# A change to a kernel

A Trainium2 kernel in raw Bass. Each change is traced through the code before it is run; then its result is given, and at the end why.

## The inputs

The reference program's inputs, by name, type and shape:

~~~text
x: float32 [2, 256, 256]
ctx_1024: float32 [2, 4096, 256]
mask_1x1xSxS2_if1: int32 [1, 1, 256, 4096]
mask_SxS2_ff0: float32 [256, 4096]
L0_xattn_Wq: float32 [256, 256]
L0_xattn_bq: float32 [256]
L0_xattn_Wk: float32 [256, 256]
L0_xattn_bk: float32 [256]
L0_xattn_Wv: float32 [256, 256]
L0_xattn_bv: float32 [256]
L0_xattn_Wo: float32 [256, 256]
L0_xattn_bo: float32 [256]
L0_attn_norm_w: float32 [256]
L0_attn_in_w: float32 [1024, 256]
L0_attn_in_b: float32 [1024]
L0_attn_dwa_k: float32 [512, 1, 4]
L0_attn_dwa_b: float32 [512]
L0_attn_A: float32 [512, 16]
L0_attn_Bm: float32 [16, 512]
L0_attn_sym_k: float32 [512, 1, 9]
L0_attn_sym_b: float32 [512]
L0_attn_pw_w: float32 [512, 512]
L0_attn_pw_b: float32 [512]
L0_attn_ha_w: float32 [256, 512]
L0_attn_ha_b: float32 [256]
L0_attn_hb_w: float32 [256, 512]
L0_attn_hb_b: float32 [256]
L0_attn_fuse_w: float32 [512, 512]
L0_attn_fuse_b: float32 [512]
L0_attn_out_w: float32 [256, 512]
L0_attn_out_b: float32 [256]
L0_ffn_ln1_g: float32 [256]
L0_ffn_ln1_b: float32 [256]
L0_ffn_w1: float32 [1024, 256]
L0_ffn_b1: float32 [1024]
L0_ffn_ln2_g: float32 [1024]
L0_ffn_ln2_b: float32 [1024]
L0_ffn_w2: float32 [256, 1024]
L0_ffn_b2: float32 [256]
L1_xattn_Wq: float32 [256, 256]
L1_xattn_bq: float32 [256]
L1_xattn_Wk: float32 [256, 256]
L1_xattn_bk: float32 [256]
L1_xattn_Wv: float32 [256, 256]
L1_xattn_bv: float32 [256]
L1_attn_Wq: float32 [256, 1024]
L1_attn_Wk: float32 [256, 1024]
L1_attn_Wv: float32 [256, 1024]
L1_attn_Wo: float32 [1024, 256]
L1_ffn_expert_embeddings: float32 [8, 256]
L1_ffn_first_linear: float32 [8, 512, 256]
L1_ffn_second_linear: float32 [8, 256, 512]
~~~

## The kernel

This version passes the check below. Parts that the changes do not touch are left out, as marked.

~~~python
from contextlib import ExitStack
import numpy as np
import concourse.bass as bass
from concourse import mybir
F32 = mybir.dt.float32
BF16 = mybir.dt.bfloat16
I32 = mybir.dt.int32
ALU = mybir.AluOpType
ACT = mybir.ActivationFunctionType
AX = mybir.AxisListType
P = 128
B, S, S2, D = 2, 256, 4096, 256
T = B * S
# ... lines 14 to 20 left out
CH = 512
# ... lines 22 to 33 left out
PAD = S + 8
FF = 1024
FT = FF // P
HM, DM = 16, 64
HALF = HM * DM // 2
# ... lines 39 to 44 left out
CONSTS = {"upper": P, "slots": CAP, "experts": E, "cos": 2 * DM, "sin": 2 * DM, "causal": 2 * S}
# ... lines 46 to 55 left out
def build(nc, t):
    ctx = ExitStack()
    with ctx:
        arena = ctx.enter_context(nc.sbuf_tensor("arena", [P, 53120], F32))
        psum = ctx.enter_context(nc.psum_tensor("psum", [P, 8, 512], F32))
# ... lines 61 to 70 left out
        MASKB = b16(33296, 8192).rearrange("p (t n) -> p t n", t=2)
# ... lines 72 to 143 left out
        UH = f32(26624, 4096).rearrange("p (t f) -> p t f", t=TT)
# ... lines 145 to 152 left out
        PT1 = f32(38912, 4096)
        WQ1 = f32(43536, 512).rearrange("p (c f) -> p c f", c=CT)
        WK1 = f32(44048, 512).rearrange("p (c f) -> p c f", c=CT)
        WV1 = f32(44560, 512).rearrange("p (c f) -> p c f", c=CT)
        HTE = f32(45072, 1024).rearrange("p (c n) -> p c n", c=CT)
        AO = f32(46096, 1024).rearrange("p (t c) -> p t c", t=TT)
        HLE = CTXN
        WQKV = [f32(16384 + 2048 * i, 2048).rearrange("p (c f) -> p c f", c=CT) for i in range(3)]
        WOM = f32(22528, 2048).rearrange("p (k f) -> p k f", k=8)
        KTM = f32(24576, 4096).rearrange("p (t f) -> p t f", t=TT)
        QTM = f32(28672, 4096).rearrange("p (t f) -> p t f", t=TT)
        VTM = QTM
        QT = f32(32768, 4096).rearrange("p (k n) -> p k n", k=8)
        OT = QT
        KT = f32(36864, 4096).rearrange("p (k n) -> p k n", k=8)
        PM = [f32(at, 512).rearrange("p (t n) -> p t n", t=2) for at in (40960, 41472, 46096, 46608)]
        PTM = [f32(at, 512) for at in (41984, 42496, 45072, 45584)]
        HEAD_SCORES = [psum[:, bank, :] for bank in (0, 1, 6, 7)]
        VALUE_BANKS = (2, 3, 4, 5, 7)
        T2 = [f32(45072 + 512 * i, 512).rearrange("p (h d) -> p h d", h=8) for i in range(2)]
        HTF = f32(43536, 1024).rearrange("p (c n) -> p c n", c=CT)
        def causal_head(n):
            return n % HM < 8
        def keys(n, qt):
            return P if causal_head(n) and qt == 0 else S
        CONST = f32(47120, N_CONSTS)
        def const(name):
            return CONST[:, CONST_AT[name]:CONST_AT[name] + CONSTS[name]]
        W1E = f32(0, 8192).rearrange("p (c e i) -> p c e i", c=CT, e=E)
        W2E = f32(8192, 8192).rearrange("p (t e h) -> p t e h", t=IT, e=E)
        EMB = f32(44560, 16).rearrange("p (c e) -> p c e", c=CT)
        SEL = f32(24576, 2048).rearrange("p (t e s) -> p t e s", t=TT, e=E)
        SELW = f32(26624, 2048).rearrange("p (t e s) -> p t e s", t=TT, e=E)
        SELT = f32(28672, 2048).rearrange("p (k n) -> p k n", k=4)
        XG = f32(30720, 1024).rearrange("p (c n) -> p c n", c=CT)
        INTER = f32(31744, 2048).rearrange("p (t n) -> p t n", t=IT)
        OE = f32(33792, 1024).rearrange("p (k c) -> p k c", k=4)
# ... lines 190 to 208 left out
        FSUM = f32(at, 64); at += 64
        FRI = f32(at, 64); at += 64
# ... lines 211 to 258 left out
        pv_done = sem("pv_done")
        pv_copied = sem("pv_copied")
        pv_turned = sem("pv_turned")
        norm_step = sem("norm_step")
        v_staged = sem("v_staged")
        out_stored = sem("out_stored")
        SIGNALS = """
            aw_loaded bm_loaded raw_loaded mix_loaded rows_loaded wo_loaded bv1_loaded l1w_loaded
            ctxt_loaded0 ctxt_loaded1 ctxk_loaded0 ctxk_loaded1 mask1_loaded0 mask1_loaded1
            qkv_loaded wom_loaded const_loaded emb_loaded w1e_loaded w2e_loaded
            w_summed w_total w_quantised
            b_out x_ready
            c_padded c_in c_in_copied c_a_weights c_conv_b c_sigmoid c_silu c_a c_a_copied
            c_habm c_habm_copied c_ha c_ha_copied c_hbpw c_hbpw_copied c_hb c_hb_copied c_fuse c_gated c_out
            d_quant d_turned d_turned_copied d_up d_hidden d_gelu d_means d_centred d_gained d_quant2 d_turned2
            d_turned2_copied d_down
# ... lines 275 to 281 stand in the diff
        on = {name: sem(name) for name in SIGNALS}
        def by_part_of(ap):
            return ap.rearrange("(c p) n -> p c n", p=P)
        block = ctx.enter_context(nc.Block())
        @block.sync
        def _(sp):
            sp.dma_start(X, t["x"].rearrange("(t p) c -> p t c", p=P)).then_inc(x_loaded, 16)
            sp.dma_start(COLT, t["cols"]).then_inc(cols_loaded, 16)
            sp.dma_start(AW, t["A"].rearrange("(t p) s -> p t s", p=P)).then_inc(on["aw_loaded"], 16)
            sp.dma_start(BV, t["rows"][:, ROW_AT["bv"]:ROW_AT["bv"] + 256].broadcast_to((P, 256)))\
              .then_inc(cols_loaded, 16)
            sp.dma_start(WQ, t["wqT"].rearrange("(c p) f -> p c f", p=P)).then_inc(wq_loaded, 16)
            sp.dma_start(WK, t["wkT"].rearrange("(c p) f -> p c f", p=P)).then_inc(wkv_loaded, 16)
            sp.dma_start(WV, t["wvT"].rearrange("(c p) f -> p c f", p=P)).then_inc(wkv_loaded, 16)
            def load_ctx(b, ch, slot):
                sp.dma_start(CTX[slot], t["ctxT"][b].rearrange("(c p) n -> p c n", p=P)
# ... lines 298 to 403 left out
            def load_mask(n):
                unit, half = n // 2, n % 2
                if n >= 2:
                    sp.wait_ge(on["e_masked"], 4 * (n - 1))
                qt = unit % 2
                load(MRING[half], t["mask1"][qt * P:(qt + 1) * P, half * 2048:(half + 1) * 2048],
# ... lines 410 to 436 left out
        def _(pool):
# ... lines 438 to 488 left out
            nc.gpsimd.memset(VAL[:, :, :, S + 4:PAD], 0.0).then_inc(on["c_padded"], 1)
            pool.wait_ge(on["c_padded"], 2)
            nc.gpsimd.memset(AWK, 0.0).then_inc(on["c_a_weights"], 1)
            nc.gpsimd.memset(ABIAS, 0.0).then_inc(on["c_a_weights"], 1)
            pool.wait_ge(on["c_a_weights"], 2)
            pool.wait_ge(on["aw_loaded"], 16)
            for m in range(IT):
                for k in range(TAPS_A):
                    nc.gpsimd.tensor_scalar(AWK[:, m, k, 0:DS], AW[:, m, :], col("dwa_k", TAPS_A * m + k), None,
                                            ALU.mult).then_inc(on["c_a_weights"], 1)
            for i in range(1, TT):
                pool.wait_ge(on["d_centred"], i)
                nc.gpsimd.tensor_tensor(UH[:, i, :], UH[:, i, :], row("g2"), ALU.mult).then_inc(on["d_gained"], 1)
            for piece in range(16):
                pool.wait_ge(on["f_rope_part"], 3 * (piece + 1))
                i, half = piece % 8 // 2, piece % 2
# ... lines 505 to 511 stand in the diff
        @block.scalar
        def _(act):
            act.wait_ge(ln_var, 1)
            nc.scalar.activation(SD[:, 0:4], SD[:, 4:8], ACT.Sqrt).then_inc(ln_sd, 1)
            for c in range(CT):
                act.wait_ge(ht_psum, c + 1)
                nc.scalar.activation(HT[:, c, :], psum[:, 6 + c, :], ACT.Copy).then_inc(ht_ready, 1)
            def copy_k(piece, f, reuse):
                act.wait_ge(k_psum, piece + 1)
                act.wait_ge(k_stored[f], reuse)
                bias = COLT[:, COL_AT["bk"] + f:COL_AT["bk"] + f + 1]
                nc.scalar.activation(K32[f], psum[:, f, :], ACT.Identity, bias=bias).then_inc(k_copied, 1)
                nc.scalar.activation(KPT[f][:, 0, :], psum[:, f, :], ACT.Identity, bias=bias).then_inc(k_copied, 1)
            def middle_part(piece, f):
                act.wait_ge(k_rest, piece + 1)
                nc.scalar.activation(KPT[f][:, 1, :], K32[f], ACT.Copy).then_inc(k_middle, 1)
            def v_tile(done, kc, bank):
                act.wait_ge(v_psum, done + 1)
                nc.scalar.activation(V[:, bass.ds(kc, 1), :, 0:DH],
                                     psum[:, bank, 0:256].rearrange("p (o h d) -> p o h d", o=1, h=H),
                                     ACT.Copy).then_inc(v_copied, 1)
# ... lines 533 to 548 left out
            def stack_max(gg, pair):
                b, j = gg // GPB, G * (gg % GPB) + 2 * pair
                act.wait_ge(m_turned, 2 * gg + pair + 1)
                nc.scalar.activation(QST[ROWS:KROWS, j:j + 2, b * S:(b + 1) * S],
                                     PX[ROWS:KROWS, :].rearrange("p (j n) -> p j n", j=2),
                                     ACT.Copy).then_inc(m_stacked, 1)
            for pair in range(2):
                stack_max(0, pair)
            for gg in range(NG):
# ... lines 558 to 579 left out
                nc.scalar.activation(PVS, PV, ACT.Copy).then_inc(pv_copied, 1)
# ... lines 581 to 586 left out
            def copy_turned(dst, scale=None):
                for c in range(CT):
                    act.wait_ge(ht_psum, CT * turns[0] + c + 1)
                    if scale is None:
                        nc.scalar.activation(dst[:, c, :], psum[:, 6 + c, :], ACT.Copy).then_inc(ht_ready, 1)
# ... lines 592 to 595 left out
            def signal(ins, name):
                ins.then_inc(on[name], 1)
# ... lines 598 to 602 left out
            signal(nc.scalar.activation(WHABM, psum[:, 4, 0:256], ACT.Copy), "c_habm_copied")
            act.wait_ge(on["c_padded"], 2)
            for j in range(8):
                act.wait_ge(on["c_in"], j + 1)
                if j < IT:
                    signal(nc.scalar.activation(VAL[:, j, :, 4:S + 4],
                                                psum[:, j, :].rearrange("p (b n) -> p b n", b=B), ACT.Identity,
                                                bias=col("in_b", IT + j)), "c_in_copied")
                else:
                    signal(nc.scalar.activation(GATE[:, j - IT, :], psum[:, j, :], ACT.Sigmoid,
                                                bias=col("in_b", j - IT)), "c_in_copied")
            act.wait_ge(on["c_a"], 1)
            signal(nc.scalar.activation(ABIAS[0:DS, :], psum[0:DS, 1, 0:1], ACT.Copy), "c_a_copied")
            act.wait_ge(on["c_a_copied"], 1)
            act.wait_ge(on["c_a"], 2)
            signal(nc.scalar.activation(AS, psum[:, 0, :], ACT.Identity, bias=ABIAS), "c_a_copied")
            for m in range(2):
                act.wait_ge(on["c_ha"], m + 1)
                signal(nc.scalar.activation(YC[:, m, :], psum[:, 5 + m, :], ACT.Identity,
                                            bias=col("ha_b", m)), "c_ha_copied")
            def sigmoids(pair):
                for m in (2 * pair, 2 * pair + 1):
                    act.wait_ge(on["c_conv_b"], 2 * TAPS_B * pair + 2 * (TAPS_B - 1) + m % 2 + 1)
                    signal(nc.scalar.activation(SB[:, m, :], CB[:, m, :], ACT.Sigmoid), "c_sigmoid")
            sigmoids(0)
            for m in range(IT):
                act.wait_ge(on["c_hbpw"], 2 * (m // 2) + 2)
                signal(nc.scalar.activation(WHBPW[:, m, :], psum[:, 2 + m // 2, m % 2 * 256:(m % 2 + 1) * 256],
                                            ACT.Copy), "c_hbpw_copied")
            act.wait_ge(on["c_hbpw"], IT + 1)
            for m in range(2):
                signal(nc.scalar.activation(HBBIAS[:, m:m + 1], psum[:, 1, 2 + m:3 + m], ACT.Identity,
# ... lines 635 to 637 left out
            for m in range(2):
                act.wait_ge(on["c_hb"], m + 1)
                signal(nc.scalar.activation(YC[:, 2 + m, :], psum[:, m, :], ACT.Identity,
                                            bias=HBBIAS[:, m:m + 1]), "c_hb_copied")
            root()
            for c in range(CT):
                act.wait_ge(on["d_turned"], c + 1)
                signal(nc.scalar.activation(HQT[:, c, :], psum[:, 6 + c, 0:256].bitcast(BF16), ACT.Copy),
                       "d_turned_copied")
            for n in range(8):
                act.wait_ge(on["d_hidden"], n + 1)
                part = UH[:, n // 2, n % 2 * 512:(n % 2 + 1) * 512]
                signal(nc.scalar.activation(part, part, ACT.Gelu), "d_gelu")
            root()
            act.wait_ge(on["d_means"], 1)
            for i in range(1, TT):
                signal(nc.scalar.activation(UH[:, i, :], UH[:, i, :], ACT.Identity, scale=SD[:, 4 + i:5 + i],
                                            bias=NEGM[:, i:i + 1]), "d_centred")
            for i in range(TT):
                act.wait_ge(on["d_turned2"], i + 1)
                signal(nc.scalar.activation(QHT[:, :, i * P:(i + 1) * P],
                                            psum[:, 4 + i, :].bitcast(BF16).rearrange("p (k n) -> p k n", k=FT),
                                            ACT.Copy), "d_turned2_copied")
            root()
            copy_turned(HTE)
            for f in range(CT):
                act.wait_ge(on["e_q"], f + 1)
                signal(nc.scalar.activation(QE[:, f, :], psum[:, f, :], ACT.Identity, bias=col("bq1", f)),
                       "e_q_copied")
            for c in range(CT):
                act.wait_ge(on["e_qc"], c + 1)
                signal(nc.scalar.activation(QC[:, c, :], psum[:, 2 + c, :], ACT.Copy, scale=D ** -0.5),
                       "e_qc_copied")
            for w in range(4):
                act.wait_ge(on["e_bias"], w + 1)
                signal(nc.scalar.activation(PE1[w % 2], PE1[w % 2], ACT.Exp, bias=ENB[:, w:w + 1],
                                            accum_out=ESUM[:, w:w + 1]), "e_exp")
                for n in range(0, 8, 2):
# ... lines 676 to 678 left out
                    signal(nc.scalar.activation(PT1[:, n * 512:(n + 1) * 512], psum[:, 4, :], ACT.Copy),
# ... lines 680 to 683 left out
            for n in range(16):
                act.wait_ge(on["f_turned"], n + 1)
                dst = QT if n < 8 else KT
                signal(nc.scalar.activation(dst[:, n % 8, :], psum[:, n % 8, :], ACT.Copy), "f_turned_copied")
            def head_exps(n):
                act.wait_ge(on["f_bias"], n + 1)
                if n >= 4:
                    act.wait_ge(on["f_pt"], n - 3)
                src = PM[n % 4] if causal_head(n) else HEAD_SCORES[n % 4].rearrange("p (t n) -> p t n", t=2)
                for qt in range(2):
                    seen = keys(n, qt)
                    signal(nc.scalar.activation(PM[n % 4][:, qt, 0:seen], src[:, qt, 0:seen], ACT.Exp, scale=DM ** -0.5,
                                                bias=FNB[:, 2 * n + qt:2 * n + qt + 1],
                                                accum_out=FSUM[:, 2 * n + qt:2 * n + qt + 1]), "f_exp")
            act.wait_ge(on["f_roped"], 16)
            head_exps(0)
            head_exps(1)
            for n in range(8):
# ... lines 702 to 716 stand in the diff
            signal(nc.scalar.activation(R1[3], R1[2], ACT.Exp), "g_logits")
            for c in range(CT):
                act.wait_ge(on["g_xg"], c + 1)
                signal(nc.scalar.activation(XG[:, c, :], psum[:, 2 + c, :], ACT.Copy), "g_xg_copied")
            for m in range(IT):
                act.wait_ge(on["g_up"], m + 1)
                signal(nc.scalar.activation(INTER[:, m, :], psum[:, 4 + m, :], ACT.Relu), "g_up_copied")
            for k in range(4):
                act.wait_ge(on["g_down"], k + 1)
                signal(nc.scalar.activation(OE[:, k, :], psum[:, k, 0:256], ACT.Copy), "g_down_copied")
        @block.vector
        def _(dve):
            dve.wait_ge(x_loaded, 16)
            for i in range(TT):
                nc.vector.bn_stats(BN[:, 6 * i:6 * i + 6], X[:, i, :]).then_inc(ln_step, 1)
# ... lines 732 to 738 left out
            nc.vector.reciprocal(SD[:, 4:8], SD[:, 0:4]).then_inc(ln_step, 1)
            dve.wait_ge(ln_step, 2 * TT + 1)
            for i in range(TT):
                nc.vector.tensor_scalar(HN[:, i, :], X[:, i, :], MV[:, 2 * i:2 * i + 1], SD[:, 4 + i:5 + i],
                                        ALU.subtract, ALU.mult).then_inc(h_ready, 1)
            dve.wait_ge(cols_loaded, 32)
            for f in range(CT):
                n = 4 * f
                dve.wait_ge(q_psum, f + 1)
                nc.vector.tensor_scalar(K32[f], psum[:, f, :], COLT[:, COL_AT["bq"] + f:COL_AT["bq"] + f + 1],
                                        DH ** -0.5, ALU.add, ALU.mult).then_inc(q_split, 1)
# ... lines 750 to 773 left out
            with dve.Fori(0, NCH // 2) as i:
                for f in range(CT):
                    split_k(2 * i + f + NCH, f)
                    part = MASKB[:, f, bass.ds(i * 2 * CH, 2 * CH)]
                    nc.vector.tensor_scalar(part, MASKI[:, f, bass.ds(i * 2 * CH, 2 * CH)], 0.0, MASKED,
                                            ALU.is_equal, ALU.mult).then_inc(mask_step, 1)
                    dve.wait_ge(mask_step, 4 * i + (2 * f + 1))
                    nc.vector.tensor_reduce(MX[1][:, bass.ds(2 * i + f, 1)], part, AX.X, ALU.min).then_inc(mask_step, 1)
# ... lines 782 to 798 left out
            def split_max(gg):
# ... lines 800 to 810 left out
                nc.vector.tensor_scalar(MPART[:, :, 0], M8, -1.0, None, ALU.mult).then_inc(m_step, 1)
                between(1)
                dve.wait_ge(m_step, n + 2)
                nc.vector.scalar_tensor_tensor(out=MR, in0=M8, scalar=-1.0, in1=MPART[:, :, 0],
                                               op0=ALU.mult, op1=ALU.subtract).then_inc(m_step, 1)
# ... lines 816 to 824 left out
            def normalise(gg):
# ... lines 826 to 829 left out
                nc.vector.reciprocal(RINV, turned[:, :, :, DH]).then_inc(norm_step, 1)
                dve.wait_ge(norm_step, n + 1)
                out = CTXN[:, 2 * b:2 * b + 2, G * DH * g:G * DH * (g + 1)].rearrange("p t (j d) -> p t j d", j=G)
                nc.vector.tensor_tensor(out, turned[:, :, :, 0:DH],
                                        RINV.unsqueeze(3).broadcast_to((P, 2, G, DH)), ALU.mult)\
# ... lines 835 to 840 left out
            def mark(ins):
                ins.then_inc(on["step_v"], 1)
                steps[0] += 1
            def done():
                dve.wait_ge(on["step_v"], steps[0])
            def quantise_weights():
# ... lines 847 to 852 left out
                mark(nc.vector.tensor_scalar(WMEAN, psum[:, 4, 0:2], 1.0 / (D * FF), 1e-5, ALU.mult, ALU.max))
                done()
                mark(nc.vector.reciprocal(WSC, WMEAN))
                done()
                for n, (w, tw) in enumerate(((W1RAW, TW1), (W2RAW, TW2))):
                    flat = tw.rearrange("p a b -> p (a b)")
                    signal = on["w_quantised"]
                    nc.vector.tensor_scalar(w, w, WSC[:, n:n + 1], ROUND, ALU.mult, ALU.add).then_inc(signal, 1)
                    dve.wait_ge(signal, 3 * n + 1)
                    nc.vector.tensor_scalar(w, w, ROUND, 1.0, ALU.subtract, ALU.min).then_inc(signal, 1)
                    dve.wait_ge(signal, 3 * n + 2)
                    nc.vector.tensor_scalar(flat, w, -1.0, None, ALU.max).then_inc(signal, 1)
# ... lines 865 to 882 left out
            def root():
                roots[0] += 1
                dve.wait_ge(ln_sd, roots[0])
                mark(nc.vector.reciprocal(SD[:, 4:8], SD[:, 0:4]))
                done()
            def deviation(factor=1.0, eps=1e-5):
                if factor == 1.0:
                    ins = nc.vector.tensor_scalar(SD[:, 4:8], mean[:, :, 1], eps, None, ALU.add)
                else:
                    ins = nc.vector.tensor_scalar(SD[:, 4:8], mean[:, :, 1], factor, eps, ALU.mult, ALU.add)
                ins.then_inc(ln_var, 1)
                root()
            def aggregate(n):
                done()
                for i in range(TT):
                    mark(nc.vector.bn_aggr(MV[:, 2 * i:2 * i + 2], BN[:, 6 * n * i:6 * n * (i + 1)]))
                done()
# ... lines 900 to 908 left out
            def centred(dst, src, i):
                return nc.vector.tensor_scalar(dst[:, i, :], src[:, i, :], MV[:, 2 * i:2 * i + 1],
                                               SD[:, 4 + i:5 + i], ALU.subtract, ALU.mult)
# ... lines 912 to 921 left out
            done()
            for i in range(TT):
                mark(nc.vector.tensor_tensor(X[:, i, :], X[:, i, :], HL[:, i, :], ALU.add))
            def silu(pair):
                for m in (2 * pair, 2 * pair + 1):
                    dve.wait_ge(on["c_sigmoid"], m + 1)
                    nc.vector.tensor_tensor(SB[:, m, :], SB[:, m, :], CB[:, m, :], ALU.mult).then_inc(on["c_silu"], 1)
            for pair in range(2):
                for k in range(TAPS_B):
                    for m in (2 * pair, 2 * pair + 1):
                        tap = col("sym_k", TAPS_B * m + k)
                        src = VAL[:, m, :, 4 + k - LEFT_B:4 + k - LEFT_B + S]
                        out = CB[:, m, :].rearrange("p (b n) -> p b n", b=B)
                        if k == 0:
                            dve.wait_ge(on["c_in_copied"], m + 1)
                            nc.vector.tensor_scalar(out, src, tap, col("sym_b", m), ALU.mult, ALU.add)\
                              .then_inc(on["c_conv_b"], 1)
                        else:
                            dve.wait_ge(on["c_conv_b"], 2 * TAPS_B * pair + 2 * (k - 1) + m % 2 + 1)
                            nc.vector.scalar_tensor_tensor(out=out, in0=src, scalar=tap, in1=out,
                                                           op0=ALU.mult, op1=ALU.add)\
                              .then_inc(on["c_conv_b"], 1)
                    if pair == 1 and k == 2:
                        silu(0)
            silu(1)
            for m in range(IT):
                dve.wait_ge(on["c_fuse"], m + 1)
                nc.vector.scalar_tensor_tensor(out=YG[:, m, :], in0=psum[:, m, :], scalar=col("fuse_b", m),
                                               in1=GATE[:, m, :], op0=ALU.add, op1=ALU.mult)\
# ... lines 951 to 953 left out
            def quantise_scale(src, tiles, per_row):
                mark(nc.vector.tensor_reduce(AMAX[:, tiles], src[:, tiles, :], AX.X, ALU.max,
                                             apply_absolute_value=True))
                done()
                mark(nc.vector.tensor_scalar(AMAX[:, tiles], AMAX[:, tiles], 1e-5, 1.0 / 127.0, ALU.max, ALU.mult))
                done()
                mark(nc.vector.reciprocal(QSC[:, tiles], AMAX[:, tiles]))
                mark(nc.vector.tensor_scalar(OSC[:, tiles], AMAX[:, tiles], per_row, None, ALU.mult))
                done()
            def rounded(src, i):
                return nc.vector.tensor_scalar(src[:, i, :], src[:, i, :], QSC[:, i:i + 1], ROUND, ALU.mult, ALU.add)
            def clipped(dst, src, i):
                return nc.vector.tensor_scalar(dst[:, i, :], src[:, i, :], ROUND, 127.0, ALU.subtract, ALU.min)
            def gained(dst, src, i, g):
                return nc.vector.scalar_tensor_tensor(out=dst[:, i, :], in0=src[:, i, :],
                                                      scalar=MV[:, 2 * i:2 * i + 1], in1=row(g),
                                                      op0=ALU.subtract, op1=ALU.mult)
            def shifted(src, i, b):
                return nc.vector.scalar_tensor_tensor(out=src[:, i, :], in0=src[:, i, :],
                                                      scalar=SD[:, 4 + i:5 + i], in1=row(b),
                                                      op0=ALU.mult, op1=ALU.add)
# ... lines 975 to 978 left out
            done()
            for i in range(TT):
                mark(shifted(HL, i, "b1"))
            done()
# ... lines 983 to 985 left out
            done()
            for i in range(TT):
                mark(clipped(HQ, HL, i))
            done()
            for i in range(TT):
                nc.vector.tensor_scalar(HQ[:, i, :], HQ[:, i, :], -128.0, None, ALU.max).then_inc(on["d_quant"], 1)
            for n in range(8):
                i, half = n // 2, n % 2
                dve.wait_ge(on["d_up"], n + 1)
                nc.vector.scalar_tensor_tensor(out=UH[:, i, half * 512:(half + 1) * 512], in0=psum[:, n, :],
                                               scalar=OSC[:, i:i + 1], in1=row("w1b")[:, half * 512:(half + 1) * 512],
                                               op0=ALU.mult, op1=ALU.add).then_inc(on["d_hidden"], 1)
# ... lines 998 to 1004 left out
            nc.vector.scalar_tensor_tensor(out=NEGM, in0=mean[:, :, 0], scalar=-1.0, in1=SD[:, 4:8],
                                           op0=ALU.mult, op1=ALU.mult).then_inc(on["d_means"], 1)
            for i in range(TT):
                if i == 0:
                    mark(gained(UH, UH, i, "g2"))
                    done()
# ... lines 1011 to 1014 left out
                done()
                quantise_scale(UH, slice(i, i + 1), WMEAN[:, 1:2])
                mark(rounded(UH, i))
                done()
                mark(clipped(QH, UH, i))
                done()
                nc.vector.tensor_scalar(QH[:, i, :], QH[:, i, :], -128.0, None, ALU.max).then_inc(on["d_quant2"], 1)
            add_to_x("d_down", 2, lambda i: nc.vector.scalar_tensor_tensor(
                out=X[:, i, :], in0=psum[:, i, 0:256], scalar=OSC[:, i:i + 1], in1=X[:, i, :],
                op0=ALU.mult, op1=ALU.add))
# ... lines 1025 to 1028 left out
            nc.vector.tensor_scalar(CQ, psum[:, 4, 0:4], D ** -0.5, None, ALU.mult).then_inc(on["e_cq_copied"], 1)
            dve.wait_ge(on["e_cq_copied"], 1)
            def mask_scores(w):
# ... lines 1032 to 1045 left out
                done()
                mark(nc.vector.tensor_tensor(ET[:, one], EM[:, one], CQ[:, one], ALU.add))
                done()
# ... lines 1049 to 1055 left out
            def norm_att(w):
                dve.wait_ge(on["e_exp"], w + 1)
                mark(nc.vector.reciprocal(ERI[:, w:w + 1], ESUM[:, w:w + 1]))
                done()
                dve.wait_ge(on["e_att"], w + 1)
                nc.vector.tensor_scalar(AO[:, w, :], psum[:, 6, 0:256], ERI[:, w:w + 1], None, ALU.mult)\
# ... lines 1062 to 1075 left out
            for piece in range(16):
                which, i, half = piece // 8, piece % 8 // 2, piece % 2
                dve.wait_ge(on["f_qkv"], piece + 1)
                if piece >= 2:
                    dve.wait_ge(on["f_roped"], piece - 1)
                src = psum[:, piece % 8, :].rearrange("p (h d) -> p h d", h=8)
                out = (KTM if which else QTM)[:, i, half * HALF:(half + 1) * HALF]\
                    .rearrange("p (h d) -> p h d", h=8)
                c = cos[:, i % 2, :].unsqueeze(1).broadcast_to((P, 8, DM))
                lo = sin[:, i % 2, 0:DM // 2].unsqueeze(1).broadcast_to((P, 8, DM // 2))
                hi = sin[:, i % 2, DM // 2:DM].unsqueeze(1).broadcast_to((P, 8, DM // 2))
                part = on["f_rope_part"]
                nc.vector.tensor_tensor(T2[piece % 2][:, :, 0:DM // 2], src[:, :, DM // 2:DM], lo, ALU.mult)\
                  .then_inc(part, 1)
                nc.vector.tensor_tensor(T2[piece % 2][:, :, DM // 2:DM], src[:, :, 0:DM // 2], hi, ALU.mult)\
                  .then_inc(part, 1)
                nc.vector.tensor_tensor(out, src, c, ALU.mult).then_inc(part, 1)
            causal = const("causal").rearrange("p (t n) -> p t n", t=2)
            def row_maxima(n):
                dve.wait_ge(on["f_scores"], n + 1)
                src = HEAD_SCORES[n % 4].rearrange("p (t n) -> p t n", t=2)
                if causal_head(n):
                    if n >= 4:
                        dve.wait_ge(on["f_pt"], n - 3)
                    for qt in range(2):
                        seen = keys(n, qt)
                        mark(nc.vector.tensor_tensor_reduce(PM[n % 4][:, qt, 0:seen], src[:, qt, 0:seen],
                                                            causal[:, qt, 0:seen],
                                                            1.0, -3.0e38, ALU.add, ALU.max,
                                                            FMX[:, 2 * n + qt:2 * n + qt + 1]))
                else:
                    mark(nc.vector.tensor_reduce(FMX[:, 2 * n:2 * n + 2], src, AX.X, ALU.max))
# ... lines 1108 to 1137 stand in the diff
            deviation()
            for i in range(TT):
                centred(HLE, X, i).then_inc(h_ready, 1)
            dve.wait_ge(on["g_logits"], 1)
            logits, hot1, hot2, weights, chosen, slot, pick = R[0], R[1], R[2], R[3], R[4], R[5], R[6]
            best1, best2, gap, egap, den, share1, share2 = R1[0], R1[1], R1[2], R1[3], R1[4], R1[5], R1[6]
            less8 = const("experts").unsqueeze(1).broadcast_to((P, TT, E))
            def over_e(ap):
                return ap.unsqueeze(2).broadcast_to((P, TT, E))
            mark(nc.vector.tensor_copy(logits, psum[:, 0, 0:TT * E].rearrange("p (t e) -> p t e", t=TT)))
            done()
            for best, hot in ((best1, hot1), (best2, hot2)):
                mark(nc.vector.tensor_reduce(best, logits, AX.X, ALU.max))
                done()
                mark(nc.vector.tensor_tensor(pick, logits, over_e(best), ALU.is_equal))
                done()
                mark(nc.vector.tensor_tensor(pick, pick, less8, ALU.mult))
                done()
                mark(nc.vector.tensor_reduce(R1[7], pick, AX.X, ALU.min))
                done()
                mark(nc.vector.tensor_tensor(hot, less8, over_e(R1[7]), ALU.is_equal))
                done()
                if best is best1:
                    mark(nc.vector.scalar_tensor_tensor(out=logits, in0=hot, scalar=-3.0e38, in1=logits,
                                                        op0=ALU.mult, op1=ALU.add))
                    done()
# ... lines 1164 to 1166 left out
            done()
            mark(nc.vector.reciprocal(share1, den))
            done()
            mark(nc.vector.tensor_tensor(share2, egap, share1, ALU.mult))
            done()
            mark(nc.vector.tensor_tensor(hot1, hot1, over_e(share1), ALU.mult))
            mark(nc.vector.tensor_tensor(hot2, hot2, over_e(share2), ALU.mult))
            done()
            mark(nc.vector.tensor_tensor(weights, hot1, hot2, ALU.add))
            done()
            nc.vector.tensor_scalar(CHOSENB, weights, 0.0, None, ALU.is_gt).then_inc(on["g_chosen"], 1)
            mark(nc.vector.tensor_scalar(chosen, weights, 0.0, None, ALU.is_gt))
            done()
            dve.wait_ge(on["g_cum"], 1)
            cum = psum[:, 1, 0:TT * E].rearrange("p (t e) -> p t e", t=TT)
            mark(nc.vector.scalar_tensor_tensor(out=slot, in0=cum, scalar=float(CAP), in1=chosen,
                                                op0=ALU.is_le, op1=ALU.mult))
            done()
            mark(nc.vector.tensor_tensor(slot, slot, cum, ALU.mult))
            done()
# ... lines 1187 to 1190 left out
            for i in range(TT):
                dve.wait_ge(on["g_sel"], i + 1)
                nc.vector.tensor_tensor(SELW[:, i], SEL[:, i],
                                        weights[:, i, :].unsqueeze(2).broadcast_to((P, E, CAP)), ALU.mult)\
# ... lines 1195 to 1202 left out
        def _(pe):
# ... lines 1204 to 1227 left out
            def project_v(tile, v, bank, slot, banks, first=False):
                if not first:
                    pe.wait_ge(v_copied, tile + (1 - banks))
                for c in range(CT):
                    last = nc.tensor.matmul(psum[:, bank, 0:256], CTX[slot][:, c, v * P:(v + 1) * P],
                                            WV[:, c, :], start=(c == 0), stop=(c == CT - 1))
                last.then_inc(v_psum, 1)
            def scores(n, masked, slot, qh, jh, qt, c, b, first=False):
                if not first:
                    pe.wait_ge(s_maxed, n - 1)
                q = QST[0:ROWS, bass.ds(qh, 1), b * S + qt * P:b * S + (qt + 1) * P]
                k = KST[slot][0:ROWS, bass.ds(jh, 1), c * CH:(c + 1) * CH]
                last = nc.tensor.matmul(SP_(c % 2), q, k, start=True, stop=not masked, skip_group_check=True)
                if masked:
                    last = nc.tensor.matmul(SP_(c % 2), IDENTB, MASKB[:, qt, c * CH:(c + 1) * CH],
                                            start=False, stop=True, skip_group_check=True)
                last.then_inc(s_ready, 1)
            def turn_max(gg, pair):
                if pair == 0:
# ... lines 1247 to 1251 left out
                for m in range(4):
                    last = nc.tensor.matmul(PX[ROWS:KROWS, m * P:(m + 1) * P], MPART[:, 4 * pair + m, :], IDENTB,
                                            start=True, stop=True)
                last.then_inc(m_turned, 1)
            def turned_scores(masked, slot, g, b, kc, u):
                for j in range(G):
                    last = nc.tensor.matmul(ST(u % 2)[:, j // 2, (j % 2) * S:(j % 2 + 1) * S],
                                            KST[slot][0:KROWS, j, bass.ds(kc * P, P)],
                                            QST[0:KROWS, G * g + j, b * S:(b + 1) * S],
                                            start=(j % 2 == 0), stop=not masked and j % 2 == 1,
                                            skip_group_check=True)
                if masked:
                    for bank in range(2):
                        for qt in range(2):
                            out = ST(u % 2)[:, bank, :].rearrange("p (j n) -> p j n", j=2)
                            last = nc.tensor.matmul(out[:, :, qt * P:(qt + 1) * P],
                                                    MASKB[:, qt, bass.ds(kc * P, P)],
                                                    IDENTB.unsqueeze(1).broadcast_to((P, 2, P)),
                                                    start=False, stop=qt == 1, skip_group_check=True)
                last.then_inc(st_ready, 1)
            def weigh_values(n, u, start, stop):
                pe.wait_ge(v_staged, n + 1)
                for j in range(G):
                    last = nc.tensor.matmul(PV[32 * j:32 * (j + 1), :],
                                            VS[u % 4][:, j * VW:j * VW + 32],
                                            PR[u % 2][:, j * S:(j + 1) * S], start=start, stop=stop,
# ... lines 1278 to 1371 left out
            def turn_context(gg):
                for qt in range(2):
                    last = nc.tensor.transpose(PX[:, qt * P:(qt + 1) * P], PVS[:, qt * P:(qt + 1) * P], IDENT)
# ... lines 1375 to 1402 left out
            def linear(out, weights, xs, m, name, width=P):
                n = len(xs)
                for k in range(n):
                    last = nc.tensor.matmul(out, weights[:, k, m * P:m * P + width], xs[k],
# ... lines 1407 to 1450 left out
            for m in range(IT):
                for k in range(TAPS_A):
                    src = VAL[:, m, :, 4 + k - LEFT_A:4 + k - LEFT_A + S]
# ... lines 1454 to 1565 left out
                if w < 3:
                    key_scores(w + 1)
                turn_exps(w)
                weigh_context(w)
            pe.wait_ge(on["bv1_loaded"], 16)
            pe.wait_ge(on["e_masked"], 32)
            bias_rows([psum[:, i, 0:256] for i in range(TT)], BV[0:1, :])
            pe.wait_ge(on["e_normed"], 4)
            turn(AO, 0)
            turned()
            for i in range(TT):
                linear_rows(psum[:, i, 0:256], tok(HTE, i), WV1, True, "e_out")
            turn(HLE, 3 * TT, h_ready)
            turned()
            pe.wait_ge(on["qkv_loaded"], 48)
            def project(which, first_wait):
                for n in range(8):
                    i, half = n // 2, n % 2
                    first_wait(n)
                    bank = VALUE_BANKS[n % 5] if which == 2 else n
                    for c in range(CT):
                        last = nc.tensor.matmul(psum[:, bank, :], HTF[:, c, i * P:(i + 1) * P],
                                                WQKV[which][:, c, half * HALF:(half + 1) * HALF],
                                                start=(c == 0), stop=(c == CT - 1))
                    last.then_inc(on["f_qkv"], 1)
            def turn_heads(src, roped, free):
                for k in range(8):
                    free(k)
                    if k == 0:
                        pe.wait_ge(on["f_roped"], roped)
                    for i in range(TT):
                        last = nc.tensor.transpose(psum[:, k, i * P:(i + 1) * P], src[:, i, k * P:(k + 1) * P],
                                                   IDENT)
                    last.then_inc(on["f_turned"], 1)
            pe.wait_ge(on["x_ready"], 4 * TT)
            project(0, lambda n: None)
            project(1, lambda n: pe.wait_ge(on["f_rope_part"], 3 * (n + 1)))
            turn_heads(QTM, 8, lambda k: pe.wait_ge(on["f_rope_part"], 24 + 3 * (k + 1)))
            turn_heads(KTM, 16, lambda k: pe.wait_ge(on["f_turned_copied"], k + 1))
# ... lines 1605 to 1623 stand in the diff
                        if k * P < keys(n, qt):
                            last = nc.tensor.transpose(psum[:, 2 + n % 2, at:at + P],
                                                       PM[n % 4][:, qt, k * P:(k + 1) * P], IDENT)
                            at += P
                last.then_inc(on["f_pt"], 1)
# ... lines 1629 to 1635 stand in the diff
                        b, h, p0, _ = unit(n)
                        q0 = P if k and causal_head(n) else 0
                        last = nc.tensor.matmul(psum[p0:p0 + DM, 4 + pair % 2, q0:S],
                                                VTM[:, 2 * b + k, h * DM:(h + 1) * DM],
                                                PTM[n % 4][:, k * S:(k + 1) * S - q0], start=(k == 0), stop=(k == 1),
# ... lines 1641 to 1659 stand in the diff
            for i in range(TT):
                linear_rows(psum[:, i, 0:256], tok(OT, i), WOM, False, "f_out")
            turn(HLE, 4 * TT, h_ready)
            turned()
            pe.wait_ge(on["emb_loaded"], 16)
            pe.wait_ge(on["x_ready"], 5 * TT)
            for i in range(TT):
                for c in range(CT):
                    last = nc.tensor.matmul(psum[:, 0, i * E:(i + 1) * E], HTF[:, c, i * P:(i + 1) * P], EMB[:, c, :],
                                            start=(c == 0), stop=(c == CT - 1))
            last.then_inc(on["g_logits"], 1)
            pe.wait_ge(on["g_chosen"], 1)
            pe.wait_ge(on["g_counters"], 2)
            for i in range(TT):
                for j in range(i + 1):
                    last = nc.tensor.matmul(psum[:, 1, i * E:(i + 1) * E], UPPER if j == i else ONESB,
# ... lines 1676 to 1686 left out
            for k in range(4):
                bank = k % 2
                if k >= 2:
                    pe.wait_ge(on["g_selt_copied"], k - 1)
                for i in range(TT):
                    last = nc.tensor.transpose(psum[:, bank, i * P:(i + 1) * P],
# ... lines 1693 to 1720 left out
def constants():
    n = np.arange(P)
    freq = (1.0 / np.float32(10000.0) ** (np.arange(0, DM, 2, dtype=np.float32) / np.float32(DM))).astype(np.float32)
    angle = np.arange(S, dtype=np.float32)[:, None] * freq[None, :]
    sign = np.concatenate([-np.ones(DM // 2), np.ones(DM // 2)])
    cos = np.cos(np.concatenate([angle, angle], axis=1).astype(np.float64))
    sin = np.sin(np.concatenate([angle, angle], axis=1).astype(np.float64)) * sign
    later = np.arange(S)[None, :] > np.arange(S)[:, None]
    tables = {"upper": n[:, None] <= n[None, :], "slots": np.tile(np.arange(1, CAP + 1), (P, 1)),
              "experts": np.tile(np.arange(E) - E, (P, 1)),
              "cos": cos.reshape(2, P, DM).transpose(1, 0, 2).reshape(P, -1),
              "sin": sin.reshape(2, P, DM).transpose(1, 0, 2).reshape(P, -1),
              "causal": (later * -1e30).reshape(2, P, S).transpose(1, 0, 2).reshape(P, -1)}
    return np.ascontiguousarray(np.concatenate([tables[k].astype(np.float32) for k in CONSTS], axis=1))
def layout(inputs):
# ... lines 1736 to 1747 left out
    return {
# ... lines 1749 to 1753 left out
        "mask": c(a["mask_1x1xSxS2_if1"].reshape(S, S2)),
# ... lines 1755 to 1764 left out
def kernel(**inputs):
# ... lines 1766 to 1774 left out
    return got.results[0]["out"].reshape(B, S, D)
~~~

## The check

Each version is built for the chip and then run in the instruction-level simulator with its race detector on. The run must end, and the outputs must be finite and agree with the reference within bounds. A version can fail by a data race, a semaphore race, a deadlock, NaN or inf, wrong values, a read of memory that it has not written, or a refusal by the build. The simulator fills memory that was never written with NaN and refuses most reads of bytes that still belong to an earlier tile.

## Change 1, to the kernel above

~~~diff
--- before.py
+++ after.py
@@ -275,7 +275,7 @@
             e_q e_q_copied e_qc e_qc_copied e_cq e_cq_copied e_scores e_masked e_bias e_exp
             e_turned e_turned_a e_turned_v e_att e_normed e_out
             f_qkv f_roped f_rope_part f_v_copied f_turned f_turned_copied f_scores f_bias f_exp
-            f_scaled f_pt f_pt_copied f_pv f_pv_copied f_out
+            f_inverse f_scaled f_pt f_pt_copied_a f_pt_copied_v f_pv f_pv_copied f_out
             g_counters g_logits g_chosen g_cum g_sel g_selw g_xg g_xg_copied g_up g_up_copied g_down
             g_down_copied g_selt g_selt_copied g_out step_v
         """.split()
@@ -505,7 +505,12 @@
                 out = (KTM if piece >= 8 else QTM)[:, i, half * HALF:(half + 1) * HALF]\
                     .rearrange("p (h d) -> p h d", h=8)
                 nc.gpsimd.tensor_tensor(out, out, T2[piece % 2], ALU.add).then_inc(on["f_roped"], 1)
-            pool.wait_ge(on["f_roped"], 16)
+            for n in range(32):
+                pool.wait_ge(on["f_inverse"], n + 1)
+                for qt in range(2):
+                    part = PM[n % 4][:, qt, 0:keys(n, qt)]
+                    nc.gpsimd.tensor_scalar(part, part, FRI[:, 2 * n + qt:2 * n + qt + 1], None, ALU.mult)\
+                      .then_inc(on["f_scaled"], 1)
             nc.gpsimd.memset(ONESB, 1.0).then_inc(on["g_counters"], 1)
             pool.wait_ge(on["const_loaded"], 16)
             nc.gpsimd.tensor_copy(UPPER, const("upper")).then_inc(on["g_counters"], 1)
@@ -702,15 +707,16 @@
                 act.wait_ge(on["f_qkv"], 16 + n + 1)
                 signal(nc.scalar.activation(VTM[:, n // 2, n % 2 * HALF:(n % 2 + 1) * HALF], psum[:, VALUE_BANKS[n % 5], :],
                                             ACT.Copy), "f_v_copied")
-            for n in range(32):
-                if n + 2 < 32:
+            for pair in range(16):
+                n = 2 * pair + 1
+                if pair + 1 < 16:
+                    head_exps(n + 1)
                     head_exps(n + 2)
                 act.wait_ge(on["f_pt"], n + 1)
-                if n >= 4:
-                    act.wait_ge(on["f_pv"], (n - 4) // 2 + 1)
+                if pair >= 2:
+                    act.wait_ge(on["f_pv"], pair - 1)
                 width = keys(n, 0) + keys(n, 1)
-                signal(nc.scalar.activation(PTM[n % 4][:, 0:width], psum[:, 2 + n % 2, 0:width], ACT.Copy),
-                       "f_pt_copied")
+                signal(nc.scalar.activation(PTM[n % 4][:, 0:width], psum[:, 3, 0:width], ACT.Copy), "f_pt_copied_a")
             root()
             copy_turned(HTF)
             act.wait_ge(on["g_logits"], 2)
@@ -1108,30 +1114,36 @@
                 done()
                 nc.vector.tensor_scalar(FNB[:, 2 * n:2 * n + 2], FMX[:, 2 * n:2 * n + 2], -(DM ** -0.5), None,
                                         ALU.mult).then_inc(on["f_bias"], 1)
-            def scale_exps(n):
+            def invert_sums(n):
                 dve.wait_ge(on["f_exp"], 2 * (n + 1))
-                mark(nc.vector.reciprocal(FRI[:, 2 * n:2 * n + 2], FSUM[:, 2 * n:2 * n + 2]))
-                done()
-                for qt in range(2):
-                    part = PM[n % 4][:, qt, 0:keys(n, qt)]
-                    nc.vector.tensor_scalar(part, part,
-                                            FRI[:, 2 * n + qt:2 * n + qt + 1], None, ALU.mult)\
-                      .then_inc(on["f_scaled"], 1)
+                nc.vector.reciprocal(FRI[:, 2 * n:2 * n + 2], FSUM[:, 2 * n:2 * n + 2]).then_inc(on["f_inverse"], 1)
+            def copy_weights(n):
+                dve.wait_ge(on["f_pt"], n + 1)
+                if n >= 4:
+                    dve.wait_ge(on["f_pv"], n // 2 - 1)
+                width = keys(n, 0) + keys(n, 1)
+                nc.vector.tensor_copy(PTM[n % 4][:, 0:width], psum[:, 2, 0:width]).then_inc(on["f_pt_copied_v"], 1)
             def copy_contexts(pair):
                 b, k = pair // 8, pair % 8
                 dve.wait_ge(on["f_pv"], pair + 1)
                 nc.vector.tensor_copy(OT[:, k, b * S:(b + 1) * S], psum[:, 4 + pair % 2, 0:S])\
                   .then_inc(on["f_pv_copied"], 1)
-            for n in range(3):
+            for n in range(4):
                 row_maxima(n)
-            scale_exps(0)
-            for n in range(32):
-                if n + 1 < 32:
-                    scale_exps(n + 1)
-                if n + 3 < 32:
-                    row_maxima(n + 3)
-                if n % 2 == 0 and n > 2:
-                    copy_contexts((n - 4) // 2)
+            for n in range(2):
+                invert_sums(n)
+            for pair in range(16):
+                n = 2 * pair
+                if pair >= 2:
+                    copy_contexts(pair - 2)
+                if pair + 2 < 16:
+                    row_maxima(n + 4)
+                copy_weights(n)
+                if pair + 2 < 16:
+                    row_maxima(n + 5)
+                if pair + 1 < 16:
+                    invert_sums(n + 2)
+                    invert_sums(n + 3)
             copy_contexts(14)
             copy_contexts(15)
             add_to_x("f_out", 4, lambda i: nc.vector.tensor_tensor(X[:, i, :], X[:, i, :], psum[:, i, 0:256], ALU.add))
@@ -1605,19 +1617,21 @@
             def unit(n):
                 b, h = n // HM, n % HM
                 return b, h, 64 * (h % 2), h // 2
-            def head_scores(n):
-                b, h, p0, k = unit(n)
-                if n >= 4:
-                    pe.wait_ge(on["f_exp"], 2 * (n - 3))
+            def head_scores(pair):
+                if pair >= 2:
+                    pe.wait_ge(on["f_exp"], 4 * (pair - 1))
                 for qt in range(2):
-                    last = nc.tensor.matmul(HEAD_SCORES[n % 4][:, qt * S:qt * S + keys(n, qt)],
-                                            QT[p0:p0 + DM, k, b * S + qt * P:b * S + (qt + 1) * P],
-                                            KT[p0:p0 + DM, k, b * S:b * S + keys(n, qt)], start=True, stop=True)
-                last.then_inc(on["f_scores"], 1)
+                    for n in (2 * pair, 2 * pair + 1):
+                        b, h, p0, k = unit(n)
+                        last = nc.tensor.matmul(HEAD_SCORES[n % 4][:, qt * S:qt * S + keys(n, qt)],
+                                                QT[p0:p0 + DM, k, b * S + qt * P:b * S + (qt + 1) * P],
+                                                KT[p0:p0 + DM, k, b * S:b * S + keys(n, qt)], start=True, stop=True)
+                        if qt:
+                            last.then_inc(on["f_scores"], 1)
             def turn_weights(n):
                 pe.wait_ge(on["f_scaled"], 2 * (n + 1))
                 if n >= 2:
-                    pe.wait_ge(on["f_pt_copied"], n - 1)
+                    pe.wait_ge(on["f_pt_copied_a" if n % 2 else "f_pt_copied_v"], n // 2)
                 at = 0
                 for k in range(2):
                     for qt in range(2):
@@ -1629,7 +1643,8 @@
             def weigh_heads(pair):
                 if pair >= 2:
                     pe.wait_ge(on["f_pv_copied"], pair - 1)
-                pe.wait_ge(on["f_pt_copied"], 2 * pair + 2)
+                pe.wait_ge(on["f_pt_copied_a"], pair + 1)
+                pe.wait_ge(on["f_pt_copied_v"], pair + 1)
                 for k in range(2):
                     for j in range(2):
                         n = 2 * pair + j
@@ -1641,19 +1656,20 @@
                                                 skip_group_check=True)
                 last.then_inc(on["f_pv"], 1)
             pe.wait_ge(on["f_turned_copied"], 16)
-            for n in range(3):
-                head_scores(n)
+            for pair in range(2):
+                head_scores(pair)
             def value_bank_copied(n):
                 if n >= 5:
                     pe.wait_ge(on["f_v_copied"], n - 4)
             project(2, value_bank_copied)
             pe.wait_ge(on["f_v_copied"], 8)
-            for n in range(32):
-                if n + 3 < 32:
-                    head_scores(n + 3)
-                turn_weights(n)
-                if n % 2 and n > 2:
-                    weigh_heads((n - 3) // 2)
+            for pair in range(16):
+                if pair + 2 < 16:
+                    head_scores(pair + 2)
+                turn_weights(2 * pair)
+                turn_weights(2 * pair + 1)
+                if pair:
+                    weigh_heads(pair - 1)
             weigh_heads(15)
             pe.wait_ge(on["wom_loaded"], 16)
             pe.wait_ge(on["f_pv_copied"], 16)
~~~

### Trace

1. Hunks in order.
 - SIGNALS: adds `f_inverse`; splits `f_pt_copied` into `f_pt_copied_a` and `f_pt_copied_v`.
 - Pool: drops `pool.wait_ge(on["f_roped"], 16)`; adds 64 in-place `tensor_scalar` on `PM[n % 4]`, scalar FRI, signal `f_scaled`.
 - ACT: loop by pair; exps two heads ahead; copies only odd heads, from bank 3 into PTM.
 - DVE: `scale_exps` becomes `invert_sums`; adds `copy_weights` for even heads from bank 2; the prologue takes the row maxima of 4 heads instead of 3.
 - PE: `head_scores` takes a pair, with `f_exp` wait `4 * (pair - 1)`; interleaves two heads; `turn_weights` and `weigh_heads` wait on the split signals; the prologue scores pairs 0 and 1 before `project(2, ...)`; main loop by pair.

2. New names. `on = {name: sem(name) for name in SIGNALS}` makes every added name, and the printed uses of `f_pt_copied` are all replaced. Totals per signal: `f_inverse` 32, `f_scaled` 64, `f_pt_copied_a` 16, `f_pt_copied_v` 16. The largest waits are 32, `2 * 32` = 64, 16 and 16, so all are reachable.

3. Pool operands. PM, FRI and the output are arena SBUF, and no PSUM is named, so the Trainium skill's PSUM page, which bars GpSimd from PSUM, is not broken. Each partition is scaled by its own scalar, so the cores do not exchange data. Does Pool read FRI before it is written? `invert_sums(n)` increments `f_inverse` on the reciprocal itself, and Pool waits for `n + 1`. The reciprocal waits `f_exp >= 2 * (n + 1)`, so both PM halves are finished by ACT as well. Ordered.

4. The removed Pool wait. Before `memset(ONESB, 1.0)`, Pool now passes `f_inverse >= 32`. That reciprocal follows ACT's exps, and ACT first waits `f_roped >= 16`. The old guarantee is implied.

5. Pair loop, deadlock question. PE pair 0: `head_scores(2)` needs `f_exp >= 4`, given by `head_exps(0)` and `head_exps(1)`, which ACT runs before its V copies. `turn_weights(0)` needs `f_scaled >= 2`, given after `f_inverse` 1, which DVE issues in its prologue. DVE pair 0: `row_maxima(4)` needs `f_scores >= 5` and `f_pt >= 1`; both come from that PE trip. `copy_weights(0)` needs `f_pt >= 1`; `row_maxima(5)` needs `f_pt >= 2`, and `turn_weights(1)` needs only `f_scaled >= 4`. ACT pair 0 runs `head_exps(2)` and `head_exps(3)`, then copies head 1 at `f_pt >= 2`. `invert_sums(2)` and `invert_sums(3)` then find `f_exp` 6 and 8. No cycle here.

6. Middle trip, pair 8. PE `head_scores(10)` needs `f_exp >= 36`, heads 0 to 17. ACT runs `head_exps(16)` and `head_exps(17)` in its trip 7. `turn_weights(16)` needs `f_pt_copied_v >= 8`, heads 0 to 14 even, done in DVE trip 7. `weigh_heads(7)` needs `f_pv_copied >= 6`, and DVE has copied contexts 0 to 5 by trip 7. Last trip: `weigh_heads(15)` needs `f_pv_copied >= 14`; DVE trip 15 runs `copy_contexts(13)`, the fourteenth. The steady loop ends.

7. PTM reuse. `copy_weights(4)` writes `PTM[0]` after `f_pv >= 1`, the pair that read heads 0 and 1. ACT's head 5 at pair 2 waits `f_pv >= 1` too. Bank 2 is read by DVE and bank 3 by ACT; the PE rewrites bank 2 for head 2 after `f_pt_copied_v >= 1`, and bank 3 for head 3 after `f_pt_copied_a >= 1`. Closed.

8. The prologue on PE. Banks: `HEAD_SCORES = [psum[:, bank, :] for bank in (0, 1, 6, 7)]`. The old `for n in range(3)` filled banks 0, 1 and 6. The new `for pair in range(2)` fills heads 0 to 3, that is banks 0, 1, 6 and 7. Next in the queue comes `project(2, value_bank_copied)`, with `VALUE_BANKS = (2, 3, 4, 5, 7)`, unchanged. For n = 0 to 3 the banks are 2, 3, 4, 5; for n = 4, `VALUE_BANKS[4]` is bank 7. Does anything hold n = 4 until head 3's scores have been read?

9. `value_bank_copied(n)` waits only `if n >= 5`, so n = 0 to 4 carry no wait. `project` has no other wait inside. DVE's `row_maxima(3)` waits `f_scores >= 4` and then reads bank 7, columns 0 to 127 and 256 to 511 (head 3 is causal: `3 % 16 < 8`). No DVE increment returns to PE before the n = 4 matmuls; `pe.wait_ge(on["f_v_copied"], 8)` stands after the projection. The n = 4 matmuls write all 512 columns of bank 7 on 128 partitions. The DVE read and that PE write of the same bytes are unordered.

10. Could an indirect chain close it? The project call is preceded by `f_turned_copied >= 16` and by scores with no wait for pairs 0 and 1. `row_maxima(3)` comes after three earlier maxima on DVE, while PE goes straight on, so head 3's scores would probably be overwritten first. The PSUM page of the Trainium skill adds that hardware does not arbitrate a TensorE write against a VectorE access in one bank and quadrant, and raises a collision. ACT's copy of V piece 4 also reads bank 7, with no order against the DVE read.

11. Weighing. Steps 2 to 7 close. Step 9 leaves one write and one read of bank 7 with nothing between them, on every schedule. Wrong maxima and overwritten scores would follow from it, but the unordered access is the earlier finding. Forecast: the race detector stops on PSUM bank 7, between the value projection's fifth piece and the maxima of head 3.

Verdict before the run: it fails with a data race (chance of passing: 3 in 100).

### Result

The version failed with a data race.

~~~text
PsumBankConflict: PSUM bank conflict (core 0): DVE READ(psum) and the earlier PE WRITE(psum) both use PSUM bank 7, partitions 0-31, and nothing orders them: the earlier instruction is PE instruction #3570 and engine DVE is only synchronized with PE instructions through #3560.
Prior Instruction I-20831 :  PE Matmult out=[dt.float32@psum_set+3584:[[4096, 128], [1, 512]]] in=[dt.float32@arena_set+21504:[[53120, 128], [1, 512]], dt.float32@arena_set+44304:[[53120, 128], [1, 128]]] start_tensor_calc=False stop_tensor_calc=True tile_size=(128, 128) tile_position=(0, 0)  update:S[f_qkv]++1
Current Instruction I-5768 : DVE TENSOR_TENSOR_REDUCE_ADD_MAX wait:S[f_scores]>=4 out=[dt.float32@arena_set+46608:[[53120, 128], [1, 128]], dt.float32@arena_set+52170:[[53120, 128], [1, 1]]] in=[dt.float32@psum_set+3584:[[4096, 128], [1, 128]], dt.float32@arena_set+47576:[[53120, 128], [1, 128]], -300000000000000000000000000000000000000, 1] isa_opcode=174 verify=True op_name=TENSOR_TENSOR_REDUCE_ADD_MAX rd1_en=True subdim=0 shape=CustomDveShape.TTSS imm2=0.0 row=1 perf_max=0 stateful=False 
~~~

## Trying a fix

Step 9 found it: PE #3570 writes psum_set+3584, bank 7 (7 * 512), with value piece n = 4, while DVE's `f_scores>=4` instruction is `row_maxima(3)`. Scores now occupy banks 0, 1, 6 and 7, so the projection must cycle through 2 to 5 only.

~~~diff
--- before.py
+++ after.py
@@ -169,5 +169,5 @@
         PTM = [f32(at, 512) for at in (41984, 42496, 45072, 45584)]
         HEAD_SCORES = [psum[:, bank, :] for bank in (0, 1, 6, 7)]
-        VALUE_BANKS = (2, 3, 4, 5, 7)
+        VALUE_BANKS = (2, 3, 4, 5)
         T2 = [f32(45072 + 512 * i, 512).rearrange("p (h d) -> p h d", h=8) for i in range(2)]
         HTF = f32(43536, 1024).rearrange("p (c n) -> p c n", c=CT)
@@ -706,5 +706,5 @@
             for n in range(8):
                 act.wait_ge(on["f_qkv"], 16 + n + 1)
-                signal(nc.scalar.activation(VTM[:, n // 2, n % 2 * HALF:(n % 2 + 1) * HALF], psum[:, VALUE_BANKS[n % 5], :],
+                signal(nc.scalar.activation(VTM[:, n // 2, n % 2 * HALF:(n % 2 + 1) * HALF], psum[:, VALUE_BANKS[n % 4], :],
                                             ACT.Copy), "f_v_copied")
             for pair in range(16):
@@ -1595,5 +1595,5 @@
                     i, half = n // 2, n % 2
                     first_wait(n)
-                    bank = VALUE_BANKS[n % 5] if which == 2 else n
+                    bank = VALUE_BANKS[n % 4] if which == 2 else n
                     for c in range(CT):
                         last = nc.tensor.matmul(psum[:, bank, :], HTF[:, c, i * P:(i + 1) * P],
@@ -1660,6 +1660,6 @@
                 head_scores(pair)
             def value_bank_copied(n):
-                if n >= 5:
-                    pe.wait_ge(on["f_v_copied"], n - 4)
+                if n >= 4:
+                    pe.wait_ge(on["f_v_copied"], n - 3)
             project(2, value_bank_copied)
             pe.wait_ge(on["f_v_copied"], 8)
~~~

Pieces 4 to 7 reuse banks 2 to 5 after `f_v_copied` reaches 1 to 4, so each old piece has been copied and bank 7 keeps head 3's scores. ACT reaches those copies after two heads' exponentials, whose scores precede the projection, so no wait cycle appears. The steady loop's counts recount cleanly. The remaining risk is a later fault that the first stop hid, notably around the left-out aliases and the later Pool memset. Chance of passing: 87 in 100.

The patched version passed the check.

The run confirms that value pieces in banks 2 to 5 clear the check; the patched version was not run on a chip. It cures the fault. It gives up one bank of slack: the fifth piece now waits for the first copy.

"must cycle through 2 to 5 only" is too strong: as head 3 is causal, a PE wait on `f_bias >= 4` before that piece would order bank 7 too.

## Why change 1 failed

The deciding rule comes from the message: a PE write and a DVE read in one PSUM bank, on the same group of 32 partitions, need a semaphore chain between them. A wait on `f_scores` orders the read after the scores, but holds back no later PE write.

Before the change the prologue scored heads 0 to 2, and `head_scores(3)` came after `pe.wait_ge(on["f_v_copied"], 8)`. On a chip the two accesses can collide and head 3's scores can be overwritten (not run).

The trace in hindsight. The forecast was right. Steps 8 and 9 decided it, and both hold: the prologue fills one bank more, and nothing holds the fifth value piece back.

Step 10 rightly finds no indirect chain: the wait `f_turned_copied >= 16` stands before the scores, not between them and the projection. It also named a further unordered pair, ACT's copy of the fifth piece against the DVE read; the patched version has it no more, since that piece left bank 7.

The counts of steps 5 to 7, `f_scores >= 5`, `f_exp >= 36`, `f_pv_copied >= 6` and `f_pv >= 1`, recount correctly, and the patched version passed with that loop unchanged.

To carry over. When a prologue is moved to run further ahead, list every PSUM bank it now fills and compare them with the bank table of the phase issued next on the PE queue, checking each wait's first index.
